# A change to a kernel

A Trainium2 kernel in raw Bass. Each change is traced through the code before it is run; then its result is given, and at the end why.

## The inputs

From the reference program:

~~~python
kernel_name = 'mk_adaln_ffn_d1_seqx_r4_deb638'
_drawn_inputs = setup_inputs
def setup_inputs(seed: int=0):
    np.random.seed(seed)
    _w = jnp.asarray
    def _rec_inputs():
        import jax
        import jax.numpy as jnp
        _rk = jax.random.key(seed)
        x = -7.109e-05 + 0.9999 * jax.random.normal(jax.random.fold_in(_rk, 1), (128, 64, 1024), jnp.float32)
        _lenS = 64 - jax.random.randint(jax.random.fold_in(_rk, 7), (128,), 0, max(1, 64 // 4) + 1, jnp.int32)
        _lenS2 = 64 - jax.random.randint(jax.random.fold_in(_rk, 8), (128,), 0, max(1, 64 // 4) + 1, jnp.int32)
        itok_B_0_15 = jax.random.randint(jax.random.fold_in(_rk, 11), (128,), 0, 16, jnp.int32)
        return (x, itok_B_0_15)
    x, itok_B_0_15 = _rec_inputs()
    def _L0_cond_setup():
        import jax, jax.numpy as jnp
        import numpy as np
        MAX_LORAS = 16
        IN, OUT = (1024, 1024)
        B, S = (8, 512)
        key = jax.random.key(seed)
        k1, k2, k3 = jax.random.split(key, 3)
        x = jax.random.normal(k1, (B, S, IN), dtype=jnp.float32)
        adapter_ids = jax.random.randint(k2, (B,), 0, MAX_LORAS)
        weight = jax.random.normal(k3, (MAX_LORAS, OUT, IN), dtype=jnp.float32) * 0.02
        return {'x': x, 'adapter_ids': adapter_ids, 'weight': weight}
    _L0_cond_all = _L0_cond_setup()
    _L0_cond_in = {k: v for k, v in _L0_cond_all.items() if k in ('weight',)}
    del _L0_cond_all
    def _L0_ffn_setup():
        import jax, jax.numpy as jnp
        import numpy as np
        B_, S, D_IN, D_OUT = (4, 512, 1024, 1024)
        N, RANK, ALPHA = (8, 16, 32)
        SCALE = ALPHA / RANK
        key = jax.random.key(seed)
        kx, ka, kb, kw, kbias = jax.random.split(key, 5)
        x = jax.random.normal(kx, (B_, S, D_IN), dtype=jnp.float32)
        lora_A = jax.random.normal(ka, (N, RANK, D_IN), dtype=jnp.float32) * (1.0 / np.sqrt(D_IN))
        lora_B = jax.random.normal(kb, (N, D_OUT, RANK), dtype=jnp.float32) * (1.0 / np.sqrt(RANK))
        W = jax.random.normal(kw, (D_OUT, D_IN), dtype=jnp.float32) * (1.0 / np.sqrt(D_IN))
        bias = jax.random.normal(kbias, (D_OUT,), dtype=jnp.float32) * 0.01
        lora_weights = jnp.full((N,), 1.0 / N, dtype=jnp.float32)
        return {'x': x, 'lora_A': lora_A, 'lora_B': lora_B, 'W': W, 'bias': bias, 'lora_weights': lora_weights}
    _L0_ffn_all = _L0_ffn_setup()
    _L0_ffn_in = {k: v for k, v in _L0_ffn_all.items() if k in ('lora_A', 'lora_B', 'W', 'bias', 'lora_weights')}
    del _L0_ffn_all
    return {'x': x, 'itok_B_0_15': itok_B_0_15, 'L0_cond_weight': _L0_cond_in['weight'], 'L0_ffn_lora_A': _L0_ffn_in['lora_A'], 'L0_ffn_lora_B': _L0_ffn_in['lora_B'], 'L0_ffn_W': _L0_ffn_in['W'], 'L0_ffn_bias': _L0_ffn_in['bias'], 'L0_ffn_lora_weights': _L0_ffn_in['lora_weights']}
def setup_inputs(seed=0):
    import zlib
    import numpy as np
    out = dict(_drawn_inputs(seed))
    spreads = {'L0_ffn_lora_weights': (0.125, 0.2)}
    factors = {'L0_ffn_bias': 7.464}
    for name, (base, spread) in spreads.items():
        noise = np.random.default_rng([zlib.crc32(name.encode()), seed]).standard_normal(out[name].shape)
        drawn = base * np.exp(spread * noise) if base else spread * noise
        out[name] = jnp.asarray(drawn.astype(out[name].dtype))
    for name, factor in factors.items():
        out[name] = (out[name] * factor).astype(out[name].dtype)
    return out
~~~

## The kernel

This version passes the check below. Parts that the changes do not touch are left out, as marked.

~~~python
import concourse.bass as bass
from concourse import mybir
from concourse.alu_op_type import AluOpType as ALU
from contextlib import ExitStack
def grouped_adaln_ffn_kernel(nc, x, ids, w, lora_a, lora_b, base_w, bias, lora_weights, out):
    f32, f32r, i32 = mybir.dt.float32, mybir.dt.float32r, mybir.dt.int32
    COPY = mybir.ActivationFunctionType.Copy
    SAMPLES, TOK, D = x.shape
    EXPERTS = w.shape[0]
    NLORA, RANK, _ = lora_a.shape
    LORA_SCALE = 32 / RANK
    P = 128
    QUADS, BLK = 4, 32
    SEG = D // QUADS
    KT = D // P
    HALF = 512
    SLOTS = (SAMPLES + EXPERTS) // 2
    TILES = SAMPLES // 2
    POS = 2 * SLOTS
    CHUNKS = D // P
    LOADS = CHUNKS // 2
    TURN = 2
    RAWS = 4
    RING = 4
    AHEAD = 3
    FOLDS = D // P
    BASES = 8
    assert NLORA * RANK == P and 2 * TOK == P and SLOTS % RING == 0 and TILES % RING == 0
    ctx = ExitStack()
    with ctx:
        def sb(name, shape, dt):
            return ctx.enter_context(nc.sbuf_tensor(name, shape, dt))
        def sem(name):
            return ctx.enter_context(nc.semaphore(name))
        weff = nc.dram_tensor("weff", [D, D], f32, kind="Internal").ap()
        y_scr = nc.dram_tensor("y_scr", [POS, TOK, D], f32, kind="Internal").ap()
        EXPERT_BYTES = KT * D * 4
        base = -(-nc.sbuf_base // 64) * 64
        arena = sb("arena", [P, (4 * EXPERT_BYTES + base - nc.sbuf_base) // 4], f32)
        w_hi = nc.alloc_sbuf_tensor_at("w_hi", [P, 2, KT, D], f32r, offset=base)
        w_lo = nc.alloc_sbuf_tensor_at("w_lo", [P, 2, KT, D], f32r, offset=base + 2 * EXPERT_BYTES)
        TILE_BYTES = KT * P * 4
        ring = -(-nc.sbuf_base // 64) * 64
        ring_arena = sb("ring_arena", [P, (2 * RING * TILE_BYTES + ring - nc.sbuf_base) // 4], f32)
        x_hi = [nc.alloc_sbuf_tensor_at(f"x_hi{b}", [P, KT, P], f32r, offset=ring + 2 * b * TILE_BYTES) for b in range(RING)]
        x_lo = [nc.alloc_sbuf_tensor_at(f"x_lo{b}", [P, KT, P], f32r, offset=ring + (2 * b + 1) * TILE_BYTES) for b in range(RING)]
        last_place = ring + 2 * (RING - 1) * TILE_BYTES
        fold_sb = nc.alloc_sbuf_tensor_at("fold_sb", [P, FOLDS, D], f32, offset=base + EXPERT_BYTES)
        spare = base + 3 * EXPERT_BYTES
        a_sb = nc.alloc_sbuf_tensor_at("a_sb", [P, D], f32, offset=spare)
        bt_sb = nc.alloc_sbuf_tensor_at("bt_sb", [P, D], f32, offset=spare + 4 * D)
        b_raw = nc.alloc_sbuf_tensor_at("b_raw", [P, NLORA, FOLDS, RANK], f32, offset=spare + 8 * D)
        b_sb = nc.alloc_sbuf_tensor_at("b_sb", [P, FOLDS, NLORA, RANK], f32, offset=spare + 12 * D)
        w0_raw = [nc.alloc_sbuf_tensor_at(f"w0_raw{i}", [P, 2 * P // BLK, SEG], f32, offset=at)
                  for i, at in enumerate((spare + 16 * D, base + EXPERT_BYTES + (FOLDS - 2) * 4 * D))]
        w_place = sb("w_place", [P, RAWS * P // BLK, SEG], f32)
        w_raw = [w_place[:, b * P // BLK:(b + 1) * P // BLK, :] for b in range(RAWS)]
        w_turn = [sb(f"w_turn{b}", [P, KT, P], f32) for b in range(TURN)]
        x_raw = [sb(f"x_raw{b}", [P, P // BLK, SEG], f32) for b in range(RING)]
        x_turn = [sb(f"x_turn{h}", [P, KT // 2, P], f32) for h in range(2)]
        stage = [sb(f"stage{b}", [P, D], f32) for b in range(2)]
        base_at = (spare + 8 * D, spare + 12 * D, last_place, last_place + TILE_BYTES, spare + 16 * D, spare + 20 * D)
        base_sb = [nc.alloc_sbuf_tensor_at(f"base_sb{i}", [P, D], f32, offset=at) for i, at in enumerate(base_at)]
        base_sb = base_sb[:4] + stage + base_sb[4:]
        first_raw = [w_place[:, b * 2 * P // BLK:(b + 1) * 2 * P // BLK, :] for b in range(2)] + w0_raw
        bias_sb = w_place[:, 0:D // SEG, :].rearrange("p m n -> p (m n)")
        spare_at = [spare + 24 * D]
        def scratch(name, shape, dt):
            n = 4
            for k in shape[1:]:
                n *= k
            at = spare_at[0]
            spare_at[0] += -(-n // 64) * 64
            assert spare_at[0] <= spare + EXPERT_BYTES
            return nc.alloc_sbuf_tensor_at(name, shape, dt, offset=at)
# ... lines 76 to 89 left out
        opens = scratch("opens", [P, 1], f32)
# ... lines 91 to 93 left out
        vals = scratch("vals", [P, 7], f32)
        at_pos = scratch("at_pos", [P, POS], f32)
        at_order = scratch("at_order", [P, SAMPLES], f32)
        at_rank = scratch("at_rank", [P, EXPERTS + 1], f32)
        slot_tab = sb("slot_tab", [4, POS], i32)
        order_tab = sb("order_tab", [2, SAMPLES], i32)
        rank_expert = sb("rank_expert", [1, EXPERTS + 1], i32)
        n_ranks = sb("n_ranks", [1, 1], i32)
        slot_sample, slot_rank, slot_opens, slot_used = [slot_tab[i:i + 1, :] for i in range(4)]
        order_sample, order_pos = [order_tab[i:i + 1, :] for i in range(2)]
        coef = sb("coef", [P, 1], f32)
        warm = sb("warm", [P, 1], f32)
        scaled_coef = sb("scaled_coef", [P, 1], f32)
        ps = [ctx.enter_context(nc.psum_tensor(f"ps{b}", [P, D], f32)) for b in range(RING)]
        ids_loaded = sem("ids_loaded")
# ... lines 109 to 117 left out
        tables = sem("tables")
# ... lines 119 to 131 left out
        w_rounded = sem("w_rounded")
        w_ready = sem("w_ready")
        x_loaded = [[sem(f"x{h}_loaded{b}") for b in range(RING)] for h in range(2)]
        first_loaded = [sem(f"first{b}_loaded") for b in range(RING)]
        first_rest = [sem(f"first{b}_rest") for b in range(RING)]
        y_loaded = [sem(f"y_loaded{b}") for b in range(RING)]
        x_turned = sem("x_turned")
        x_rounded = sem("x_rounded")
        x_ready = sem("x_ready")
        tile_done = sem("tile_done")
        moved = sem("moved")
        stored = [sem(f"stored{b}") for b in range(2)]
        bias_loaded = sem("bias_loaded")
        rest_loaded = [sem(f"rest_loaded{b}") for b in range(2)]
        rest_biased = sem("rest_biased")
        out_added = sem("out_added")
        end_half = sem("end_half")
# ... lines 149 to 151 left out
        FOLD_BANK = [3, 0, 1, 2, 3, 1, 2, 3]
        FOLD_FREE = [next((g + 1 for g in range(f - 1, -1, -1) if FOLD_BANK[g] == FOLD_BANK[f]), 0) for f in range(FOLDS)]
        block = ctx.enter_context(nc.Block())
        def fold_rows(tensor, f):
            return tensor.rearrange("(p f) n -> f p n", f=FOLDS)[f]
        def entry(eng, table, i, top):
            return eng.value_load(table[:, bass.ds(i, 1)], min_val=0, max_val=top)
        def load_sample(eng, n, b, h, loaded, quads=range(QUADS)):
            sample = entry(eng, slot_sample, 2 * n + h, SAMPLES - 1)
            if not (isinstance(n, int) and n < RING):
                eng.wait_ge(x_turned, 2 * n - (2 * RING - 2))
            rows = x[bass.ds(sample, 1)].rearrange("a (j m) n -> (a j) m n", m=2)
            for q in quads:
                eng.dma_start(x_raw[b][BLK * q:BLK * (q + 1), 2 * h:2 * h + 2, :],
                              rows[:, :, q * SEG:(q + 1) * SEG]).then_inc(loaded, 16)
        def load_first(eng, c, quads, loaded):
            rows = w[0][2 * c * P:2 * (c + 1) * P, :].rearrange("(m j) n -> j m n", j=BLK)
            for q in quads:
                eng.dma_start(first_raw[c][BLK * q:BLK * (q + 1), :, :],
                              rows[:, :, q * SEG:(q + 1) * SEG]).then_inc(loaded[c], 16)
        @block.sync
        def _(sp):
            def load_expert(k, src):
                for c in range(CHUNKS):
                    if isinstance(k, int) and k == 1 and c < RAWS:
                        sp.wait_ge(w_turned, 2 * (c // 2 + 1))
                    else:
                        sp.wait_ge(w_turned, k * CHUNKS + (c - RAWS + 1))
                    rows = src[c * P:(c + 1) * P, :].rearrange("(m j) n -> j m n", j=BLK)
                    for q in (0, 2, 1, 3):
                        sp.dma_start(w_raw[c % RAWS][BLK * q:BLK * (q + 1), :, :],
                                     rows[:, :, q * SEG:(q + 1) * SEG]).then_inc(w_loaded[c % RAWS], 16)
            def one(tensor, i):
                return tensor[bass.ds(i, 1)].rearrange("a s n -> (a s) n")
# ... lines 186 to 200 left out
            def load_rest(t, b, stores=None):
                samples = [entry(sp, order_sample, 2 * t + h, SAMPLES - 1) for h in range(2)]
                if stores is not None:
                    sp.wait_ge(out_stored[b], stores)
                for h in range(2):
                    sp.dma_start(stage[b][h * TOK:(h + 1) * TOK, :], one(x, samples[h])).then_inc(rest_loaded[b], 16)
            def load_next_expert(slot):
                opens = entry(sp, slot_opens, 2 * slot, 1)
                with sp.If(opens > 0):
                    rank = entry(sp, slot_rank, 2 * slot, EXPERTS - 1)
                    load_rank(rank + 1)
                with sp.Else():
                    sp.nop()
            def load_rank(k):
                e = entry(sp, rank_expert, k, EXPERTS)
                with sp.If(e < EXPERTS):
                    load_expert(k, one(w, entry(sp, rank_expert, k, EXPERTS - 1)))
                with sp.Else():
                    sp.wait_ge(weff_ready, 16 * FOLDS)
                    load_expert(k, weff)
                sp.nop()
# ... lines 222 to 248 left out
            def out_step(g, u, last):
                t = g * RING + u
                if not last:
                    load_y(t + RING, g + 1, u)
                if not (last and u + 2 >= RING):
                    load_rest(t + 2, u % 2, g * (32 * RING // 2) + 32 * (u // 2 + 1))
# ... lines 255 to 261 left out
            sp.wait_ge(out_added, t + 1)
            sp.dma_start(one(out, s)[:, HALF:D], stage[t % 2][TOK:2 * TOK, HALF:D]).then_inc(out_stored[t % 2], 16)
            for b in range(2):
                sp.wait_ge(out_stored[b], 32 * TILES // 2 + (32 if b == t % 2 else 0))
        @block.gpsimd
        def _(pool):
            nc.gpsimd.iota(iota_i[:, :], [[1, POS]], base=0, channel_multiplier=0).then_inc(iotas, 1)
            nc.gpsimd.iota(chan_i[:, :], [[0, 1]], base=0, channel_multiplier=1).then_inc(iotas, 1)
            pool.dma_start(coef[:, :],
                           lora_weights.rearrange("(n a b) -> n a b", a=1, b=1).to_broadcast([NLORA, RANK, 1])
                           ).then_inc(coef_loaded, 16)
            pool.wait_ge(b_loaded, 16)
            nc.gpsimd.tensor_copy(b_sb[:, :, :, :], b_raw[:, :, :, :].rearrange("p n f r -> p f n r")).then_inc(b_sorted, 1)
            def load_x(n, b):
                for h in range(2):
                    load_sample(pool, n, b, h, x_loaded[h][b])
            def load_base(f):
                pool.dma_start(base_sb[f][:, :], fold_rows(base_w, f)).then_inc(base_loaded[f], 16)
            pool.wait_ge(tables, 1)
            for h in range(2):
                load_sample(pool, 0, 0, h, first_rest[0], (2, 3))
            load_first(pool, LOADS - 1, (2, 3), w0_rest)
            for h in range(2):
                load_sample(pool, 1, 1, h, first_rest[1], (2, 3))
            pool.wait_ge(b_turned, 1)
            for f in range(6):
                load_base(f)
            pool.wait_ge(w_turned, 6)
            for f in range(6, FOLDS):
                load_base(f)
            for h in range(2):
                load_sample(pool, 3, 3, h, first_rest[3])
            for f in range(FOLDS):
                pool.wait_ge(base_added, f + 1)
                pool.dma_start(fold_rows(weff, f), fold_sb[:, f, :]).then_inc(weff_ready, 16)
            for h in range(2):
                load_sample(pool, RING, 0, h, first_rest[0])
            load_x(RING + 1, 1)
            pool.wait_ge(w_turned, 2 * CHUNKS - 2)
            load_x(RING + 2, 2)
            load_x(RING + 3, 3)
            with pool.Fori(2, SLOTS // RING) as g:
                for b in range(RING):
                    load_x(RING * g + b, b)
            pool.wait_ge(bias_loaded, 16)
            with pool.Fori(0, TILES // 2) as g:
                for b in range(2):
                    pool.wait_ge(rest_loaded[b], g * 32 + 32)
                    nc.gpsimd.tensor_tensor(stage[b][:, :], stage[b][:, :],
                                            bias_sb, ALU.add).then_inc(rest_biased, 1)
        @block.scalar
        def _(act):
# ... lines 314 to 318 left out
            nc.scalar.activation(warm[:, :], ones[:, 0:1], COPY)
            def round_w(k, par, chunks=range(CHUNKS)):
                for c in chunks:
                    act.wait_ge(w_turned, k * CHUNKS + (c + 1))
                    dst = w_hi[:, bass.ds(par, 1), :, c * P:(c + 1) * P].rearrange("p a t m -> p (a t) m")
                    nc.scalar.activation(dst, w_turn[c % TURN][:, :, :], COPY).then_inc(w_rounded, 1)
            def round_x(n, b):
                if not (isinstance(n, int) and n < RING):
                    act.wait_ge(tile_done, n - (RING - 1))
                for h in range(2):
                    act.wait_ge(x_turned, 2 * n + (h + 1))
                    nc.scalar.activation(x_hi[b][:, h * KT // 2:(h + 1) * KT // 2, :],
                                         x_turn[h][:, :, :], COPY).then_inc(x_rounded, 1)
            def round_next_expert(slot):
                opens = entry(act, slot_opens, 2 * slot, 1)
                with act.If(opens > 0):
                    rank = entry(act, slot_rank, 2 * slot, EXPERTS - 1)
                    act.wait_ge(tile_done, slot)
                    round_w(rank + 1, (rank + 1) % 2)
                with act.Else():
                    act.nop()
            def move_y(slot, u, g):
                act.wait_ge(tile_done, slot + 1)
                if not (isinstance(slot, int) and slot < 2):
                    act.wait_ge(stored[u % 2], g * (16 * RING // 2) + 16 * (u // 2))
                nc.scalar.activation(stage[u % 2][:, :], ps[u][:, :], COPY).then_inc(moved, 1)
                act.wait_ge(moved, slot + 1)
                act.dma_start(y_scr[bass.ds(2 * slot, 2)].rearrange("a s n -> (a s) n"),
                              stage[u % 2][:, :]).then_inc(stored[u % 2], 16)
            act.wait_ge(coef_loaded, 16)
            nc.scalar.activation(scaled_coef[:, :], coef[:, :], COPY, scale=LORA_SCALE).then_inc(coef_scaled, 1)
            act.wait_ge(coef_scaled, 1)
            act.wait_ge(b_turned, 1)
            nc.scalar.activation(bt_sb[:, :], ps[3][:, :], COPY, scale=scaled_coef[:, 0:1]).then_inc(b_scaled, 1)
            def move_fold(f):
                act.wait_ge(folded, f + 1)
                nc.scalar.activation(fold_sb[:, f, :], ps[FOLD_BANK[f]][:, :], COPY).then_inc(fold_moved, 1)
            round_w(0, 0, [0, 1])
            move_fold(0)
# ... lines 358 to 365 left out
            for f in range(5, FOLDS):
                move_fold(f)
            act.wait_ge(tables, 2)
            round_x(1, 1)
            round_x(2, 2)
# ... lines 371 to 376 left out
            round_w(1, 1, range(CHUNKS // 2, CHUNKS))
            for slot in range(1, RING):
                if slot > 1:
                    round_x(slot + AHEAD, (slot + AHEAD) % RING)
                round_next_expert(slot)
                move_y(slot, slot, 0)
            with act.Fori(1, SLOTS // RING) as g:
                for u in range(RING):
                    slot = g * RING + u
                    round_x(slot + AHEAD, (u + AHEAD) % RING)
                    round_next_expert(slot)
                    move_y(slot, u, g)
            def out_step(g, u, last):
                t = g * RING + u
                if not (last and u + AHEAD >= RING):
                    round_x(t + (SLOTS + AHEAD), (u + AHEAD) % RING)
                act.wait_ge(out_added, t + 1)
                for h in range(2):
                    s = entry(act, order_sample, 2 * t + h, SAMPLES - 1)
                    act.dma_start(out[bass.ds(s, 1)].rearrange("a s n -> (a s) n"),
                                  stage[u % 2][h * TOK:(h + 1) * TOK, :]).then_inc(out_stored[u % 2], 16)
            with act.Fori(0, TILES // RING - 1) as g:
                for u in range(RING):
# ... lines 400 to 406 left out
            for h in range(2):
                act.dma_start(rows[h][:, 0:HALF], stage[t % 2][h * TOK:(h + 1) * TOK, 0:HALF]).then_inc(out_stored[t % 2], 16)
            act.wait_ge(out_added, t + 1)
            act.dma_start(rows[0][:, HALF:D], stage[t % 2][0:TOK, HALF:D]).then_inc(out_stored[t % 2], 16)
        @block.vector
        def _(dve):
            step = [0]
            def link(ins):
                step[0] += 1
                ins.then_inc(routing, 1)
                dve.wait_ge(routing, step[0])
            tt, tsc, cp = nc.vector.tensor_tensor, nc.vector.tensor_scalar, nc.vector.tensor_copy
            def turn_w(k, c):
                if isinstance(k, int) and k == 0:
                    load, part = c // 2, c % 2
                    raw = first_raw[load][:, part * P // BLK:(part + 1) * P // BLK, :]
                    if part == 0 and load < LOADS - 1:
                        dve.wait_ge(w0_loaded[load], 16 * QUADS)
                    elif part == 0:
                        dve.wait_ge(w0_loaded[load], 16 * 2)
                        dve.wait_ge(w0_rest[load], 16 * 2)
                else:
                    raw = w_raw[c % RAWS]
                    dve.wait_ge(w_loaded[c % RAWS], 16 * QUADS * (c // RAWS + 1) + (k - 1) * (16 * QUADS * CHUNKS // RAWS))
                if not (isinstance(k, int) and k == 0 and c < TURN):
                    dve.wait_ge(w_ready, k * CHUNKS + (c - TURN + 1))
                nc.vector.transpose(w_turn[c % TURN][:, :, :].rearrange("p t (m j) -> p m t j", j=BLK),
                                    raw.rearrange("p m (t i) -> p m t i", i=BLK)
                                    ).then_inc(w_turned, 1)
# ... lines 436 to 472 left out
            turn_w(0, 0)
            dve.wait_ge(listed, 1)
            cp(slot_tab[:, :], ps[1][0:4, 0:POS]).then_inc(tables, 1)
            dve.wait_ge(listed, 2)
            link(cp(order_tab[:, :], ps[1][0:2, HALF:HALF + SAMPLES]))
            link(tsc(n_ranks[:, :], ps[2][0:1, 32:33], 1.0, None, ALU.add))
            tsc(rank_expert[:, :], ps[2][0:1, 0:EXPERTS + 1], float(EXPERTS), None, ALU.add).then_inc(tables, 1)
            turn_w(0, 1)
            def split_w(k, par, c):
                dve.wait_ge(w_rounded, k * CHUNKS + (c + 1))
                part = slice(c * P, (c + 1) * P)
                hi = w_hi[:, bass.ds(par, 1), :, part].rearrange("p a t m -> p (a t) m")
                lo = w_lo[:, bass.ds(par, 1), :, part].rearrange("p a t m -> p (a t) m")
                tt(lo, w_turn[c % TURN][:, :, :], hi, ALU.subtract).then_inc(w_ready, 1)
            def prepare_w(k, par, chunks=range(CHUNKS)):
                for c in chunks:
                    if not (isinstance(k, int) and k == 0 and c < TURN):
                        turn_w(k, c)
                    if c != chunks[0]:
                        split_w(k, par, c - 1)
                split_w(k, par, chunks[-1])
            def prepare_x(n, b, raw, load, loaded=x_loaded, loads=QUADS):
                for sems in loaded:
                    dve.wait_ge(sems[raw], load * (16 * loads) + 16 * loads)
                turn_x(n, b, raw)
            def prepare_first(n):
                if n < 3:
                    dve.wait_ge(first_loaded[n], (4, 4, 8)[n] * 16)
                if n != 2:
                    dve.wait_ge(first_rest[n % RING], (4, 4, 0, 8, 12)[n] * 16)
                turn_x(n, n % RING, n % RING)
            def turn_x(n, b, raw):
                for h in range(2):
                    if not (isinstance(n, int) and n == 0):
                        dve.wait_ge(x_ready, 2 * n + (h - 1))
                    ts = slice(h * KT // 2 * BLK, (h + 1) * KT // 2 * BLK)
                    for s in range(2):
                        last = nc.vector.transpose(
                            x_turn[h][:, :, s * TOK:(s + 1) * TOK].rearrange("p t (j m) -> p m t j", m=2),
                            x_raw[raw][:, 2 * s:2 * s + 2, ts].rearrange("p m (t i) -> p m t i", i=BLK))
                    last.then_inc(x_turned, 1)
                for h in range(2):
                    dve.wait_ge(x_rounded, 2 * n + (h + 1))
                    ts = slice(h * KT // 2, (h + 1) * KT // 2)
                    tt(x_lo[b][:, ts, :], x_turn[h][:, :, :], x_hi[b][:, ts, :], ALU.subtract).then_inc(x_ready, 1)
            def prepare_next_expert(slot):
                opens = entry(dve, slot_opens, 2 * slot, 1)
                with dve.If(opens > 0):
                    rank = entry(dve, slot_rank, 2 * slot, EXPERTS - 1)
                    prepare_w(rank + 1, (rank + 1) % 2)
                with dve.Else():
                    dve.nop()
            def x_index(n):
                return n // RING - (1 if n % RING else 2)
            prepare_w(0, 0, range(0, CHUNKS // 2))
            prepare_first(0)
            prepare_w(0, 0, range(CHUNKS // 2, CHUNKS))
            prepare_first(1)
            def add_base(f):
                dve.wait_ge(fold_moved, f + 1)
                dve.wait_ge(base_loaded[f], 16)
                tt(fold_sb[:, f, :], fold_sb[:, f, :], base_sb[f][:, :], ALU.add).then_inc(base_added, 1)
            for f in range(6):
                add_base(f)
            prepare_first(2)
            for f in range(6, FOLDS):
                add_base(f)
            prepare_first(3)
            prepare_w(1, 1, range(0, CHUNKS // 2))
            prepare_first(4)
            prepare_w(1, 1, range(CHUNKS // 2, CHUNKS))
            for slot in range(1, RING):
                n = slot + AHEAD
                if slot > 1:
                    prepare_x(n, n % RING, n % RING, x_index(n))
                prepare_next_expert(slot)
            with dve.Fori(1, SLOTS // RING - 1) as g:
                for u in range(RING):
                    slot = g * RING + u
                    v = u + AHEAD
                    prepare_x(slot + AHEAD, v % RING, v % RING, g + x_index(v))
                    prepare_next_expert(slot)
            for u in range(RING):
                slot = SLOTS - RING + u
                n = slot + AHEAD
                if n < SLOTS:
                    prepare_x(n, n % RING, n % RING, x_index(n))
                else:
                    prepare_x(n, n % RING, n % RING, (n - SLOTS) // RING, [y_loaded], 2 * QUADS)
                prepare_next_expert(slot)
            def out_step(g, u, last):
                t = g * RING + u
                v = u + AHEAD
                if not (last and v >= RING):
                    prepare_x(t + (SLOTS + AHEAD), v % RING, v % RING, g + v // RING, [y_loaded], 2 * QUADS)
                dve.wait_ge(tile_done, t + (SLOTS + 1))
                dve.wait_ge(rest_biased, t + 1)
                tt(stage[u % 2][:, :], ps[u][:, :], stage[u % 2][:, :], ALU.add).then_inc(out_added, 1)
            with dve.Fori(0, TILES // RING - 1) as g:
                for u in range(RING):
# ... lines 573 to 577 left out
            for half in range(2):
# ... lines 579 to 581 left out
                else:
                    dve.wait_ge(tile_done, SLOTS + t + 1)
                tt(stage[t % 2][:, cols], ps[t % RING][:, cols], stage[t % 2][:, cols], ALU.add
                   ).then_inc(out_added if half else end_added, 1)
            route_steps[:] = [spread_step, compared_step, opened_step, slots_step, listed_step]
        @block.tensor
        def _(pe):
            mm = nc.tensor.matmul
            spread_step, compared_step, opened_step, slots_step, listed_step = route_steps
            pe.wait_ge(routing, spread_step)
            mm(ps[3][:, 0:SAMPLES], ones[:, :], diag[:, :], start=True, stop=True).then_inc(spread, 1)
            pe.wait_ge(routing, compared_step)
            mm(ps[0][:, 0:1], more[:, :], ones[:, 0:1], start=True, stop=True)
            mm(ps[0][:, 1:2], same[:, :], ones[:, 0:1], start=True, stop=True).then_inc(counted, 1)
            pe.wait_ge(routing, opened_step)
            mm(ps[0][:, HALF:HALF + 1], more[:, :], opens[:, :], start=True, stop=True).then_inc(ranked, 1)
            pe.wait_ge(b_sorted, 1)
            for f in range(FOLDS):
                last = nc.tensor.transpose(ps[3][:, f * P:(f + 1) * P], b_sb[:, f, :, :].rearrange("p n r -> p (n r)"), ident[:, :])
            last.then_inc(b_turned, 1)
            pe.wait_ge(routing, slots_step)
            mm(ps[1][0:4, 0:POS], vals[:, 0:4], at_pos[:, :], start=True, stop=True).then_inc(listed, 1)
            pe.wait_ge(routing, listed_step)
            mm(ps[1][0:2, HALF:HALF + SAMPLES], vals[:, 4:6], at_order[:, :], start=True, stop=True)
            mm(ps[2][0:1, 0:EXPERTS + 1], vals[:, 6:7], at_rank[:, :], start=True, stop=True)
            mm(ps[2][0:1, 32:33], opens[:, :], ones[:, 0:1], start=True, stop=True).then_inc(listed, 1)
            def fold(f):
                if f == 2:
                    pe.wait_ge(tables, 2)
                elif f >= 4:
                    pe.wait_ge(fold_moved, FOLD_FREE[f])
                for half in range(2):
                    cols = slice(half * HALF, (half + 1) * HALF)
                    last = mm(ps[FOLD_BANK[f]][:, cols], bt_sb[:, f * P:(f + 1) * P], a_sb[:, cols],
                              start=True, stop=True)
                last.then_inc(folded, 1)
            pe.wait_ge(b_scaled, 1)
            pe.wait_ge(a_loaded, 16)
            for f in range(5):
                fold(f)
            def products(b, par, n, ready, halves=range(2), end=False):
                for half in halves:
                    cols = slice(half * HALF, (half + 1) * HALF)
                    hi = [w_hi[:, bass.ds(par, 1), t, cols].rearrange("p a m -> p (a m)") for t in range(KT)]
                    lo = [w_lo[:, bass.ds(par, 1), t, cols].rearrange("p a m -> p (a m)") for t in range(KT)]
                    pe.wait_ge(w_rounded, ready + (half + 1) * CHUNKS // 2)
                    for t in range(KT):
                        if half == 0 and t % (KT // 2) == 0:
                            pe.wait_ge(x_rounded, n * 2 + (1 + t // (KT // 2)))
                        mm(ps[b][:, cols], x_hi[b][:, t, :], hi[t], start=t == 0, stop=False)
                    if half == 0:
                        pe.wait_ge(x_ready, n * 2 + 2)
                    for t in range(KT):
                        mm(ps[b][:, cols], x_lo[b][:, t, :], hi[t], start=False, stop=False)
                    pe.wait_ge(w_ready, ready + (half + 1) * CHUNKS // 2)
                    for t in range(KT):
                        last = mm(ps[b][:, cols], x_hi[b][:, t, :], lo[t], start=False, stop=t == KT - 1)
                if halves[-1] == 1:
                    last.then_inc(tile_done, 1)
                elif end:
                    last.then_inc(end_half, 1)
            pe.wait_ge(fold_moved, 2)
            products(0, 0, 0, 0, [0])
# ... lines 645 to 647 left out
            def run_slot(slot, u):
                used = entry(pe, slot_used, 2 * slot, 1)
                with pe.If(used > 0):
                    rank = entry(pe, slot_rank, 2 * slot, EXPERTS - 1)
                    products(u, rank % 2, slot, rank * CHUNKS)
                with pe.Else():
                    pe.wait_ge(x_ready, 2 * slot + 2)
                    for half in range(2):
                        last = mm(ps[u][:, half * HALF:(half + 1) * HALF], x_hi[u][:, 0, :],
                                  x_hi[u][:, 0:KT // 2, :], start=True, stop=True)
                    last.then_inc(tile_done, 1)
            for slot in range(1, RING):
                pe.wait_ge(fold_moved, FOLDS - RING + slot + 1)
                run_slot(slot, slot)
            with pe.Fori(1, SLOTS // RING) as g:
                for u in range(RING):
                    slot = g * RING + u
                    pe.wait_ge(moved, slot - (RING - 1))
                    run_slot(slot, u)
            ranks = entry(pe, n_ranks, 0, EXPERTS)
            par = pe.snap(ranks % 2)
            ready = pe.snap(ranks * CHUNKS)
            for u in range(RING):
                pe.wait_ge(moved, SLOTS - RING + u + 1)
                products(u, par, SLOTS + u, ready)
            def out_tile(t, u):
                pe.wait_ge(out_added, t - (RING - 1))
                products(u, par, t + SLOTS, ready)
# ... lines 676 to 685 left out
_INS = ['x', 'itok_B_0_15', 'L0_cond_weight', 'L0_ffn_lora_A', 'L0_ffn_lora_B', 'L0_ffn_W', 'L0_ffn_bias',
        'L0_ffn_lora_weights']
_OUTS = [((128, 64, 1024), 'float32')]
def kernel(**inputs):
# ... lines 690 to 695 left out
    for name in _INS:
        a = _np.ascontiguousarray(inputs[name])
        arrays[f"in_{name}_dram"] = a
        args.append(nc.dram_tensor(f"in_{name}_dram", a.shape, _mybir.dt.from_np(a.dtype), kind="ExternalInput").ap())
    for i, (shape, dtype) in enumerate(_OUTS):
        dt = _mybir.dt.from_np(_np.dtype(dtype))
        args.append(nc.dram_tensor(f"out_{i}_dram", shape, dt, kind="ExternalOutput").ap())
# ... lines 703 to 706 left out
~~~

## The check

Each version is built for the chip and then run in the instruction-level simulator with its race detector on. The run must end, and the outputs must be finite and agree with the reference within bounds. A version can fail by a data race, a semaphore race, a deadlock, NaN or inf, wrong values, a read of memory that it has not written, or a refusal by the build. The simulator fills memory that was never written with NaN and refuses most reads of bytes that still belong to an earlier tile.

## Change 1, to the kernel above

~~~diff
--- before.py
+++ after.py
@@ -25,6 +25,7 @@
     AHEAD = 3
     FOLDS = D // P
     BASES = 8
+    SOLO = range(RING, SAMPLES // 2)
     assert NLORA * RANK == P and 2 * TOK == P and SLOTS % RING == 0 and TILES % RING == 0
     ctx = ExitStack()
     with ctx:
@@ -42,8 +43,9 @@
         TILE_BYTES = KT * P * 4
         ring = -(-nc.sbuf_base // 64) * 64
         ring_arena = sb("ring_arena", [P, (2 * RING * TILE_BYTES + ring - nc.sbuf_base) // 4], f32)
-        x_hi = [nc.alloc_sbuf_tensor_at(f"x_hi{b}", [P, KT, P], f32r, offset=ring + 2 * b * TILE_BYTES) for b in range(RING)]
-        x_lo = [nc.alloc_sbuf_tensor_at(f"x_lo{b}", [P, KT, P], f32r, offset=ring + (2 * b + 1) * TILE_BYTES) for b in range(RING)]
+        x_both = nc.alloc_sbuf_tensor_at("x_both", [P, 2 * RING, KT, P], f32r, offset=ring)
+        x_hi = [x_both[:, 2 * b, :, :] for b in range(RING)]
+        x_lo = [x_both[:, 2 * b + 1, :, :] for b in range(RING)]
         last_place = ring + 2 * (RING - 1) * TILE_BYTES
         fold_sb = nc.alloc_sbuf_tensor_at("fold_sb", [P, FOLDS, D], f32, offset=base + EXPERT_BYTES)
         spare = base + 3 * EXPERT_BYTES
@@ -55,10 +57,12 @@
                   for i, at in enumerate((spare + 16 * D, base + EXPERT_BYTES + (FOLDS - 2) * 4 * D))]
         w_place = sb("w_place", [P, RAWS * P // BLK, SEG], f32)
         w_raw = [w_place[:, b * P // BLK:(b + 1) * P // BLK, :] for b in range(RAWS)]
-        w_turn = [sb(f"w_turn{b}", [P, KT, P], f32) for b in range(TURN)]
         x_raw = [sb(f"x_raw{b}", [P, P // BLK, SEG], f32) for b in range(RING)]
         x_turn = [sb(f"x_turn{h}", [P, KT // 2, P], f32) for h in range(2)]
-        stage = [sb(f"stage{b}", [P, D], f32) for b in range(2)]
+        rows_by = sb("rows_by", [P, (2 + TURN) * D], f32)
+        stage = [rows_by[:, b * D:(b + 1) * D] for b in range(2)]
+        w_turn = [rows_by[:, (2 + b) * D:(3 + b) * D].rearrange("p (t m) -> p t m", m=P) for b in range(TURN)]
+        low_rows = rows_by[0:TOK, 2 * D:3 * D]
         base_at = (spare + 8 * D, spare + 12 * D, last_place, last_place + TILE_BYTES, spare + 16 * D, spare + 20 * D)
         base_sb = [nc.alloc_sbuf_tensor_at(f"base_sb{i}", [P, D], f32, offset=at) for i, at in enumerate(base_at)]
         base_sb = base_sb[:4] + stage + base_sb[4:]
@@ -99,6 +103,9 @@
         order_tab = sb("order_tab", [2, SAMPLES], i32)
         rank_expert = sb("rank_expert", [1, EXPERTS + 1], i32)
         n_ranks = sb("n_ranks", [1, 1], i32)
+        twin = sb("twin", [1, SLOTS], i32)
+        alone = scratch("alone", [1, SLOTS], f32)
+        own = scratch("own", [1, SLOTS], f32)
         slot_sample, slot_rank, slot_opens, slot_used = [slot_tab[i:i + 1, :] for i in range(4)]
         order_sample, order_pos = [order_tab[i:i + 1, :] for i in range(2)]
         coef = sb("coef", [P, 1], f32)
@@ -139,6 +146,7 @@
         x_rounded = sem("x_rounded")
         x_ready = sem("x_ready")
         tile_done = sem("tile_done")
+        copied = sem("copied")
         moved = sem("moved")
         stored = [sem(f"stored{b}") for b in range(2)]
         bias_loaded = sem("bias_loaded")
@@ -157,8 +165,9 @@
         def entry(eng, table, i, top):
             return eng.value_load(table[:, bass.ds(i, 1)], min_val=0, max_val=top)
         def load_sample(eng, n, b, h, loaded, quads=range(QUADS)):
-            sample = entry(eng, slot_sample, 2 * n + h, SAMPLES - 1)
-            if not (isinstance(n, int) and n < RING):
+            late = not (isinstance(n, int) and n < RING)
+            sample = entry(eng, *((twin, n) if late and h else (slot_sample, 2 * n + h)), SAMPLES - 1)
+            if late:
                 eng.wait_ge(x_turned, 2 * n - (2 * RING - 2))
             rows = x[bass.ds(sample, 1)].rearrange("a (j m) n -> (a j) m n", m=2)
             for q in quads:
@@ -294,6 +303,7 @@
             for f in range(FOLDS):
                 pool.wait_ge(base_added, f + 1)
                 pool.dma_start(fold_rows(weff, f), fold_sb[:, f, :]).then_inc(weff_ready, 16)
+            pool.wait_ge(tables, 3)
             for h in range(2):
                 load_sample(pool, RING, 0, h, first_rest[0])
             load_x(RING + 1, 1)
@@ -337,14 +347,33 @@
                     round_w(rank + 1, (rank + 1) % 2)
                 with act.Else():
                     act.nop()
-            def move_y(slot, u, g):
+            def y_room(slot, u, g):
                 act.wait_ge(tile_done, slot + 1)
                 if not (isinstance(slot, int) and slot < 2):
                     act.wait_ge(stored[u % 2], g * (16 * RING // 2) + 16 * (u // 2))
-                nc.scalar.activation(stage[u % 2][:, :], ps[u][:, :], COPY).then_inc(moved, 1)
+            def store_y(slot, u):
                 act.wait_ge(moved, slot + 1)
                 act.dma_start(y_scr[bass.ds(2 * slot, 2)].rearrange("a s n -> (a s) n"),
                               stage[u % 2][:, :]).then_inc(stored[u % 2], 16)
+            def move_y(slot, u, g):
+                y_room(slot, u, g)
+                nc.scalar.activation(stage[u % 2][:, :], ps[u][:, :], COPY).then_inc(moved, 1)
+                store_y(slot, u)
+            def move_and_round(slot, u, g):
+                opens = entry(act, slot_opens, 2 * (slot + 1), 1)
+                with act.If(opens > 0):
+                    rank = entry(act, slot_rank, 2 * (slot + 1), EXPERTS - 1)
+                    y_room(slot, u, g)
+                    nc.scalar.activation(stage[u % 2][:, :], ps[u][:, :], COPY)
+                    act.wait_ge(w_ready, rank * CHUNKS + CHUNKS)
+                    nc.scalar.activation(low_rows, ps[u][TOK:P, :], COPY).then_inc(copied, 1)
+                    round_w(rank + 1, (rank + 1) % 2)
+                with act.Else():
+                    y_room(slot, u, g)
+                    nc.scalar.activation(stage[u % 2][:, 0:HALF], ps[u][:, 0:HALF], COPY).then_inc(copied, 1)
+                    nc.scalar.activation(stage[u % 2][:, HALF:D], ps[u][:, HALF:D], COPY).then_inc(moved, 1)
+                act.wait_ge(copied, slot - (RING - 1))
+                store_y(slot, u)
             act.wait_ge(coef_loaded, 16)
             nc.scalar.activation(scaled_coef[:, :], coef[:, :], COPY, scale=LORA_SCALE).then_inc(coef_scaled, 1)
             act.wait_ge(coef_scaled, 1)
@@ -380,12 +409,18 @@
                     round_x(slot + AHEAD, (slot + AHEAD) % RING)
                 round_next_expert(slot)
                 move_y(slot, slot, 0)
-            with act.Fori(1, SLOTS // RING) as g:
+            round_x(RING + AHEAD, AHEAD)
+            round_next_expert(RING)
+            with act.Fori(1, SAMPLES // 2 // RING) as g:
                 for u in range(RING):
                     slot = g * RING + u
-                    round_x(slot + AHEAD, (u + AHEAD) % RING)
+                    round_x(slot + (1 + AHEAD), u)
+                    move_and_round(slot, u, g)
+            for slot in range(SAMPLES // 2, SLOTS):
+                if slot > SAMPLES // 2:
+                    round_x(slot + AHEAD, (slot + AHEAD) % RING)
                     round_next_expert(slot)
-                    move_y(slot, u, g)
+                move_y(slot, slot % RING, slot // RING)
             def out_step(g, u, last):
                 t = g * RING + u
                 if not (last and u + AHEAD >= RING):
@@ -476,6 +511,7 @@
             dve.wait_ge(listed, 2)
             link(cp(order_tab[:, :], ps[1][0:2, HALF:HALF + SAMPLES]))
             link(tsc(n_ranks[:, :], ps[2][0:1, 32:33], 1.0, None, ALU.add))
+            link(tsc(alone[:, :], ps[2][0:1, HALF:HALF + SLOTS], -1.0, 1.0, ALU.mult, ALU.add))
             tsc(rank_expert[:, :], ps[2][0:1, 0:EXPERTS + 1], float(EXPERTS), None, ALU.add).then_inc(tables, 1)
             turn_w(0, 1)
             def split_w(k, par, c):
@@ -491,17 +527,18 @@
                     if c != chunks[0]:
                         split_w(k, par, c - 1)
                 split_w(k, par, chunks[-1])
-            def prepare_x(n, b, raw, load, loaded=x_loaded, loads=QUADS):
+            def prepare_x(n, b, raw, load, loaded=x_loaded, loads=QUADS, solo=False):
                 for sems in loaded:
                     dve.wait_ge(sems[raw], load * (16 * loads) + 16 * loads)
-                turn_x(n, b, raw)
+                turn_x(n, b, raw, solo)
             def prepare_first(n):
                 if n < 3:
                     dve.wait_ge(first_loaded[n], (4, 4, 8)[n] * 16)
                 if n != 2:
                     dve.wait_ge(first_rest[n % RING], (4, 4, 0, 8, 12)[n] * 16)
-                turn_x(n, n % RING, n % RING)
-            def turn_x(n, b, raw):
+                turn_x(n, n % RING, n % RING, n in SOLO)
+            def turn_x(n, b, raw, solo):
+                pair = entry(dve, slot_used, 2 * n + 1, 1) if solo else None
                 for h in range(2):
                     if not (isinstance(n, int) and n == 0):
                         dve.wait_ge(x_ready, 2 * n + (h - 1))
@@ -514,16 +551,32 @@
                 for h in range(2):
                     dve.wait_ge(x_rounded, 2 * n + (h + 1))
                     ts = slice(h * KT // 2, (h + 1) * KT // 2)
-                    tt(x_lo[b][:, ts, :], x_turn[h][:, :, :], x_hi[b][:, ts, :], ALU.subtract).then_inc(x_ready, 1)
-            def prepare_next_expert(slot):
+                    if solo:
+                        tt(x_lo[b][:, ts, 0:TOK], x_turn[h][:, :, 0:TOK], x_hi[b][:, ts, 0:TOK], ALU.subtract)
+                        lows = x_both[:, bass.ds(pair + 2 * b, 1), ts, TOK:P].rearrange("p a t m -> p (a t) m")
+                        tt(lows, x_turn[h][:, :, TOK:P], x_hi[b][:, ts, TOK:P], ALU.subtract).then_inc(x_ready, 1)
+                    else:
+                        tt(x_lo[b][:, ts, :], x_turn[h][:, :, :], x_hi[b][:, ts, :], ALU.subtract).then_inc(x_ready, 1)
+            def join_y(slot, u):
+                dve.wait_ge(copied, slot - RING)
+                pair = entry(dve, slot_used, 2 * slot - 1, 1)
+                tt(rows_by[0:TOK, bass.ds(pair * ((2 - u % 2) * D) + u % 2 * D, D)], ps[u][0:TOK, :],
+                   low_rows, ALU.add).then_inc(moved, 1)
+                dve.wait_ge(moved, slot)
+            def prepare_next_expert(slot, joined=None):
                 opens = entry(dve, slot_opens, 2 * slot, 1)
                 with dve.If(opens > 0):
+                    if joined is not None:
+                        join_y(slot, joined)
                     rank = entry(dve, slot_rank, 2 * slot, EXPERTS - 1)
                     prepare_w(rank + 1, (rank + 1) % 2)
                 with dve.Else():
                     dve.nop()
             def x_index(n):
                 return n // RING - (1 if n % RING else 2)
+            pairs = slot_sample.rearrange("a (n h) -> a h n", h=2)
+            link(tt(own[:, :], alone[:, :], pairs[:, 0, :], ALU.mult))
+            tt(twin[:, :], own[:, :], pairs[:, 1, :], ALU.add).then_inc(tables, 1)
             prepare_w(0, 0, range(0, CHUNKS // 2))
             prepare_first(0)
             prepare_w(0, 0, range(CHUNKS // 2, CHUNKS))
@@ -541,25 +594,23 @@
             prepare_w(1, 1, range(0, CHUNKS // 2))
             prepare_first(4)
             prepare_w(1, 1, range(CHUNKS // 2, CHUNKS))
-            for slot in range(1, RING):
+            for slot in range(1, RING + 1):
                 n = slot + AHEAD
                 if slot > 1:
-                    prepare_x(n, n % RING, n % RING, x_index(n))
+                    prepare_x(n, n % RING, n % RING, x_index(n), solo=True)
                 prepare_next_expert(slot)
-            with dve.Fori(1, SLOTS // RING - 1) as g:
+            with dve.Fori(0, (SAMPLES // 2 - RING) // RING - 1) as g:
                 for u in range(RING):
-                    slot = g * RING + u
-                    v = u + AHEAD
-                    prepare_x(slot + AHEAD, v % RING, v % RING, g + x_index(v))
-                    prepare_next_expert(slot)
-            for u in range(RING):
-                slot = SLOTS - RING + u
+                    n = g * RING + (2 * RING + u)
+                    prepare_x(n, u, u, g + x_index(2 * RING + u), solo=True)
+                    prepare_next_expert(g * RING + (RING + 1 + u), u)
+            for slot in range(SAMPLES // 2 - AHEAD, SLOTS):
                 n = slot + AHEAD
                 if n < SLOTS:
                     prepare_x(n, n % RING, n % RING, x_index(n))
                 else:
                     prepare_x(n, n % RING, n % RING, (n - SLOTS) // RING, [y_loaded], 2 * QUADS)
-                prepare_next_expert(slot)
+                prepare_next_expert(slot, (slot - 1) % RING if slot <= SAMPLES // 2 else None)
             def out_step(g, u, last):
                 t = g * RING + u
                 v = u + AHEAD
@@ -604,6 +655,8 @@
             pe.wait_ge(routing, listed_step)
             mm(ps[1][0:2, HALF:HALF + SAMPLES], vals[:, 4:6], at_order[:, :], start=True, stop=True)
             mm(ps[2][0:1, 0:EXPERTS + 1], vals[:, 6:7], at_rank[:, :], start=True, stop=True)
+            mm(ps[2][0:1, HALF:HALF + SLOTS], vals[:, 3:4], at_pos[:, :].rearrange("p (n h) -> p h n", h=2)[:, 1, :],
+               start=True, stop=True)
             mm(ps[2][0:1, 32:33], opens[:, :], ones[:, 0:1], start=True, stop=True).then_inc(listed, 1)
             def fold(f):
                 if f == 2:
@@ -656,10 +709,36 @@
                         last = mm(ps[u][:, half * HALF:(half + 1) * HALF], x_hi[u][:, 0, :],
                                   x_hi[u][:, 0:KT // 2, :], start=True, stop=True)
                     last.then_inc(tile_done, 1)
+            def solo_products(b, par, n, ready):
+                pe.wait_ge(x_ready, n * 2 + 2)
+                for half in range(2):
+                    cols = slice(half * HALF, (half + 1) * HALF)
+                    hi = [w_hi[:, bass.ds(par, 1), t, cols].rearrange("p a m -> p (a m)") for t in range(KT)]
+                    lo = [w_lo[:, bass.ds(par, 1), t, cols].rearrange("p a m -> p (a m)") for t in range(KT)]
+                    pe.wait_ge(w_rounded, ready + (half + 1) * CHUNKS // 2)
+                    for t in range(KT):
+                        mm(ps[b][:, cols], x_hi[b][:, t, :], hi[t], start=t == 0, stop=False)
+                    pe.wait_ge(w_ready, ready + (half + 1) * CHUNKS // 2)
+                    for t in range(KT):
+                        last = mm(ps[b][:, cols], x_hi[b][:, t, :], lo[t], start=False, stop=t == KT - 1)
+                last.then_inc(tile_done, 1)
+            def run_pair_or_solo(slot, u):
+                pair = entry(pe, slot_used, 2 * slot + 1, 1)
+                with pe.If(pair > 0):
+                    rank = entry(pe, slot_rank, 2 * slot, EXPERTS - 1)
+                    products(u, rank % 2, slot, rank * CHUNKS)
+                with pe.Else():
+                    rank = entry(pe, slot_rank, 2 * slot, EXPERTS - 1)
+                    solo_products(u, rank % 2, slot, rank * CHUNKS)
             for slot in range(1, RING):
                 pe.wait_ge(fold_moved, FOLDS - RING + slot + 1)
                 run_slot(slot, slot)
-            with pe.Fori(1, SLOTS // RING) as g:
+            with pe.Fori(1, SAMPLES // 2 // RING) as g:
+                for u in range(RING):
+                    slot = g * RING + u
+                    pe.wait_ge(moved, slot - (RING - 1))
+                    run_pair_or_solo(slot, u)
+            with pe.Fori(SAMPLES // 2 // RING, SLOTS // RING) as g:
                 for u in range(RING):
                     slot = g * RING + u
                     pe.wait_ge(moved, slot - (RING - 1))
~~~

### Trace

1. Hunks in order.
- `SOLO` = slots 4..63.
- `x_both` replaces x_hi/x_lo, same bytes.
- `rows_by` [128, 4096] holds stage0, stage1, w_turn0, w_turn1; `low_rows` aliases w_turn[0] on partitions 0..63.
- `twin`, `alone`, `own`, semaphore `copied`.
- `load_sample` reads `twin` for late h=1; Pool waits `tables` 3.
- ACT: `move_and_round`, new loop bounds.
- DVE: `alone`, solo `turn_x`, `join_y`, `twin`, new loops.
- PE: matmul into bank 1 of ps[2], `solo_products`, split loop.

2. Tables. The new matmul writes ps[2][0:1, 512:584], with start and stop, before the matmul that carries `listed` 2. The Trainium skill, "PSUM — Partial Sum Buffer", states that matmuls complete in program order, so `dve.wait_ge(listed, 2)` covers it. fold(2) overwrites ps[2] only after `tables` 2, incremented after the link on `alone`. `alone` = 1 − used[2n+1]; `twin` = alone·sample[2n] + sample[2n+1]. This is right if an unused position lists sample 0, as a one-hot matmul gives; the lines that fill `at_pos` are left out. Does DVE read `slot_sample` after a wait on its writer `cp(slot_tab...)`? That copy increments `tables`, not `routing`. Three linked DVE instructions follow, each waited on, and DVE's queue is in order. `own` → `twin` is linked. Pool reads `twin` after `tables` 3; its first late load is n=4. The SP calls to `load_sample` are left out.

3. Scratch aliasing. `alone` and `own` lie in the w_lo parity 1 region, past spare+24·D·... like the other scratch, 320 bytes each; the last read is at `twin`, long before `prepare_w(1, 1, ...)`, whose waits on `w_loaded` and `w_rounded` intervene. `tables` 3 is observed by Pool only, but DVE's later `add_base` chain is in order behind it.

4. DVE loop counts. Static slots 1..4 prepare n=5,6,7 (slot 1 skips; n=4 came from `prepare_first(4)`, solo). The Fori runs g=0..13: n = 8..63, `prepare_next_expert` slots 5..60, joined=u. For g=0,u=0, slot 5 joins slot 4, bank 0 = u. Load index g + x_index(8+u): x_index(8)=0, x_index(9)=1, and n=12 gives 1 = x_index(12). Static slots 61..71: n=64..74; joins for 61..64 with (slot−1)%4. ACT: round_x(7), round_next_expert(4), then slots 4..63 with round_x(8..67) and opens of slot+1 (5..64). Tail: slot 64 only moves, slot 65 rounds x 68. Every n and every slot appears once.

5. Counting `copied` and `moved`. Each slot 4..63 increments `copied` once; after slot s it reads s−3, matching `act.wait_ge(copied, slot - (RING - 1))`. `join_y(slot)` waits slot−4 = (s+1)−4 = s−3. `moved` gets one per slot, from ACT in the Else branch or DVE in the join; after s it is s+1, and `dve.wait_ge(moved, slot)` equals s+1. Can ACT's and DVE's increments mix? ACT's increment for s+1 follows `store_y(s)`, which waited `moved` s+1. DVE's increment for s follows `copied` s−3, whose instruction follows `store_y(s-1)`'s wait on `moved` s. Ordered both ways.

6. Join, solo case (pair=0). Offset u%2·D is stage[u%2] rows 0..63, written just before by ACT's full copy without an increment. The next ACT instruction increments `copied`, and the ACT queue is strict FIFO, so the wait covers both. PSUM reads: ACT's two reads of ps[u] precede `copied`, DVE reads after it, PE rewrites after `moved`. No bank overlap. `store_y` waits `copied` and `moved`, covering both writers.

7. Join, pair case. Offset 2·D: output is `low_rows` itself, in place, a discarded value; stage keeps ACT's copy. The sum is finite.

8. Operand legality. `activation(low_rows, ps[u][TOK:P, :])` moves partitions 64..127 to 0..63, both quadrant starts, 64 partitions; the Trainium skill does not say whether ScalarE accepts the shift, so a refusal is possible. The join has one PSUM input and one SBUF input, both from partition 0. Its output uses a register offset in fp32 SBUF. `own` multiplies f32 by i32 on one partition.

9. `low_rows` against w_turn[0]. The last readers of w_turn[0] for rank r are round_w chunk 6 and split_w chunk 6. With `rank` = slot_rank of s+1 = r (an opening slot), weights r were prepared when rank r−1 opened; `w_ready` ≥ (r+1)·8 covers all splits of r, and each split waited on `w_rounded`. Next writer `turn_w(r+1, 0)` comes after `dve.wait_ge(moved, slot)`, so the join has finished reading. ACT's write of `low_rows` precedes `copied`, which DVE waited on. Closed by those two waits.

10. The dropped `act.wait_ge(tile_done, slot)` of round_next_expert: `y_room(s)` waits tile_done s+1, the same value for opening slot s+1. DVE's w_lo writes follow `w_rounded`.

11. Deadlock? ACT at s: round_x(s+4) needs tile_done s+1 and x_turned from DVE's prepare_x(s+4), which DVE issues just before prepare_next_expert(s+1). DVE waits x_rounded inside prepare_x, ACT supplies it, then `copied`, then join, turn_w, round_w, store_y. PE slot s needs x_ready(s), weights prepared earlier and `moved` s−3. PE slot s+1 uses rank r weights, already ready. Pool's load of n needs x_turned 2n−6 only. No cycle.

12. Is every solo slot joined? A solo slot ends its expert group, so the next slot opens a new rank, provided that next slot is used. The last used slot might be solo with no opener. Used slots number 64 + (odd groups)/2, and the count of odd groups is even since 128 is even. A solo last slot means at least two odd groups, so at least 65 slots and index ≥ 64, outside SOLO. If slots 4..63 are all used, `solo_products` never meets an empty slot; the routing lines that would show it are left out. Solo slot 63 is joined through opens of 64.

13. Solo arithmetic. x_hi columns 0..63 hold hi, columns 64..127 are overwritten with x − hi of the duplicate sample (index pair+2b = 2b). PE yields hi·(Whi+Wlo) on rows 0..63 and lo·(Whi+Wlo) on rows 64..127; their sum is the product. For slots 0..3 and 64+, the normal path holds; a twin duplicate at n≥64 goes to an unused position.

14. In-place write to x_hi by DVE: ACT wrote it before `x_rounded`, waited on. PE in solo waits `x_ready` 2n+2 before any read. In the pair case `lows` is x_lo, and PE reads x_hi after `x_rounded` as before. A checker that resolved the register pattern conservatively might flag that, but addresses are concrete at run time. `x_ready` rides on the second tt; the first precedes it in FIFO order. `x_both` overlaps base_sb 2 and 3 as x_hi3/x_lo3 did; single-name aliasing of `rows_by` with base_sb 4, 5 is unchanged in bytes. Rows 64..127 of a solo stage are finite ACT copies.

15. Weighing. No certain fault is found. The riskiest access is `low_rows` over w_turn[0], closed by `act.wait_ge(w_ready, rank * CHUNKS + CHUNKS)` and `dve.wait_ge(moved, slot)`. Residual risks: a refusal for the partition shift, registers or SBUF space (growth about 288 bytes), and the un-incremented ACT and DVE writes. The forecast is a pass.

Verdict before the run: it passes the check (chance of passing: 62 in 100).

### Result

The version passed the check. It also gave the right result on a Trainium2 chip.

## Why change 1 passed

A near version read memory that it had not written, or went out of bounds:

~~~text
RuntimeError: Attempt to read data for sbuf tensor x_lo0_55 (id: 14) accessed memory that's potentially conflicting with
  - x_both_59 (line 48, 
~~~

From that version to this one (the hunks that bear on the fault; 10 others are left out):

~~~diff
--- before.py
+++ after.py
@@ -44,7 +44,7 @@
         ring = -(-nc.sbuf_base // 64) * 64
         ring_arena = sb("ring_arena", [P, (2 * RING * TILE_BYTES + ring - nc.sbuf_base) // 4], f32)
-        x_hi = [nc.alloc_sbuf_tensor_at(f"x_hi{b}", [P, KT, P], f32r, offset=ring + 2 * b * TILE_BYTES) for b in range(RING)]
-        x_lo = [nc.alloc_sbuf_tensor_at(f"x_lo{b}", [P, KT, P], f32r, offset=ring + (2 * b + 1) * TILE_BYTES) for b in range(RING)]
         x_both = nc.alloc_sbuf_tensor_at("x_both", [P, 2 * RING, KT, P], f32r, offset=ring)
+        x_hi = [x_both[:, 2 * b, :, :] for b in range(RING)]
+        x_lo = [x_both[:, 2 * b + 1, :, :] for b in range(RING)]
         last_place = ring + 2 * (RING - 1) * TILE_BYTES
         fold_sb = nc.alloc_sbuf_tensor_at("fold_sb", [P, FOLDS, D], f32, offset=base + EXPERT_BYTES)
~~~

The weakest place is the DVE write `lows = x_both[:, bass.ds(pair + 2 * b, 1), ts, TOK:P]`. Index 2b+1 (pair=1) fills the upper columns of `x_lo[b]`, which `products` reads; index 2b (pair=0) overwrites those of `x_hi[b]`, which `solo_products` reads.

The deciding rule comes from the check and the message, not from the Trainium skill: most reads are refused when their bytes were last written under another tensor. `x_hi = [x_both[:, 2 * b, :, :] ...]` and the matching `x_lo` line make every writer and reader of the x tiles use one tensor.

The near version kept `x_hi{b}` and `x_lo{b}` as separate tensors under `x_both`. Its message names `x_lo0_55` against `x_both_59`. This is likely a paired slot on ring place 0 (the first candidate is slot 4), where `lows` is written as `x_both` index 1 and PE then reads `x_lo[0]`. The addresses are the same, so the refusal likely concerns naming only; no chip run of that version is shown.

The separate tensors also stood in the original kernel, where each part was written under its own tensor's name before it was read.

Ordering of the new write holds through `pe.wait_ge(x_ready, n * 2 + 2)`. `low_rows` over `w_turn[0]` holds through `act.wait_ge(w_ready, rank * CHUNKS + CHUNKS)` and `dve.wait_ge(moved, slot)`.

The trace in hindsight. The forecast was right. Steps 5, 9, 12 and 14 decided it. No step tested the tensor name under which the `lows` bytes are read, the fault of the near version.

Step 2 is false in "fold(2) overwrites ps[2]": `FOLD_BANK[2]` is 1, so fold(2) writes ps[1]; fold(3) first overwrites ps[2], issued behind the same `tables` 2 wait.

Step 11 is false in "needs x_turned 2n−6 only": load 4 also follows `tables` 3, and load 6 follows `w_turned` 14.

Steps 2 and 12 rested on left-out routing lines. The build accepted the ScalarE partition shift, the registers and the space; the race detector accepted the un-incremented writes, and the chip run was right.

To carry over. When a change adds a wider tensor over existing SBUF tensors so that a register can pick the destination, check that every later reader of those bytes uses a view of that same tensor, or that the bytes are rewritten under the reader's name first.
